# A change to a kernel

A Trainium2 kernel in raw Bass. Each change is traced through the code before it is run; then its result is given, and at the end why.

## The inputs

From the reference program:

~~~python
kernel_name = 'mk_decoder_postln_d1_seqx_r8_e6f4ec'
~~~

The reference program's inputs, by name, type and shape:

~~~text
x: float32 [8, 100, 512]
ctx_4096: float32 [8, 1444, 512]
L0_attn_Lambda_ri: float32 [64, 2]
L0_attn_p_ri: float32 [64, 2]
L0_attn_q_ri: float32 [64, 2]
L0_attn_Vc_ri: float32 [64, 64, 2]
L0_attn_Ct_ri: float32 [1, 64, 2]
L0_attn_Bp: float32 [64, 1]
L0_attn_D: float32 [1]
L0_attn_log_step: float32 [1]
L0_xattn_Wq: float32 [512, 4096]
L0_xattn_Wk: float32 [512, 512]
L0_xattn_Wv: float32 [512, 512]
L0_xattn_Wo: float32 [4096, 512]
L0_ffn_w1: float32 [1376, 512]
L0_ffn_w3: float32 [1376, 512]
L0_ffn_w2: float32 [512, 1376]
L0_ffn_lora_A1: float32 [16, 512]
L0_ffn_lora_B1: float32 [1376, 16]
L0_ffn_lora_A3: float32 [16, 512]
L0_ffn_lora_B3: float32 [1376, 16]
L0_ffn_lora_A2: float32 [16, 1376]
L0_ffn_lora_B2: float32 [512, 16]
~~~

## The kernel

This version passes the check below. Parts that the changes do not touch are left out, as marked.

~~~python
import math
from contextlib import ExitStack
import numpy as np
import concourse.bass as bass
from concourse import mybir
FP32 = mybir.dt.float32
FP16 = mybir.dt.float16
BF16 = mybir.dt.bfloat16
ALU = mybir.AluOpType
ACT = mybir.ActivationFunctionType
AX = mybir.AxisListType
B, TOK, DM = 8, 100, 512
# ... lines 13 to 15 left out
NH, NKV, HD = 32, 4, 128
# ... lines 17 to 19 left out
KC = DM // 128
EPS = 1e-5
# ... lines 22 to 29 left out
SX = 32.0
SW = 512.0
SQ = 32.0
SP_LOG2 = 13
SO = 256.0
SG = 64.0
SR = 1024.0
def ch_rows(c):
    return 128 if c < NCH - 1 else LASTK
def split_chain(eng, sem):
    count = [0]
    def link(ins):
        count[0] += 1
# ... lines 43 to 59 stand in the diff
        sem = lambda n: ctx.enter_context(nc.semaphore(n))
        ident = sb("a_ident", [128, 128])
        lam, pq, ct = sb("lam", [NST, 2]), sb("pq", [NST, 2, 2]), sb("ct", [NST, 2])
        vc, bp = sb("vc", [NST, NST, 2]), sb("bp", [NST, NST])
        vcb, bpair = sb("vcb", [NST, NST, 2]), sb("bpair", [NST, 2, 2])
        bswap = sb("bswap", [NST, 2, 2])
        num, numx = sb("num", [NST, 2, 2, 2]), sb("numx", [NST, 2, 2, 2])
        ls, alpha, nlam, alr = sb("ls", [NST, 1]), sb("alpha", [NST, 1]), sb("nlam", [NST, 2]), sb("alr", [NST, 1])
        els = sb("els", [NST, 1])
        omega = sb("omega", [NST, 3, DM])
        dre, dim, tmpa, tmpb = (sb(f"s4_{n}", [NST, DM]) for n in ("dre", "dim", "ta", "tb"))
        rre, rim = sb("s4_rre", [NST, DM]), sb("s4_rim", [NST, DM])
        ksum = sb("ksum", [128, KC, 4, 2])
        wpl = sb("wpl", [128, 2, KC])
        cx = [sb(f"cx{i}", [128, 2, KC]) for i in range(8)]
        cxt = sb("cxt", [128, 2, KC])
        bfly, bt = sb("bfly", [128, 2, 4]), sb("bt", [128, 4, 2])
        dft = sb("dft", [128, 2, DM])
        krow = sb("krow", [1, 128 + DM])
        toep = sb("toep", [128, DM])
# ... lines 80 to 88 stand in the diff
        qst = sb("qst", [128, 2, B, GQ], FP16)
        ring = ctx.enter_context(nc.psum_tensor("a_ring", [128, 2, 2, 512], FP32))
        pmisc = ctx.enter_context(nc.psum_tensor("a_misc", [128, 4, 512], FP32))
        names = ("xr_done", "x_in", "param_in", "table_in", "dft_in", "alpha_exp", "dve_chain", "res_done", "ksum_mm",
                 "bfly_done", "kt_mm", "krow_done", "krow_out", "toep_in", "xT_mm", "xT_done", "y_mm", "y_used",
                 "sqrt_in", "sqrt_out", "x1_done", "x1T_mm", "ring_hi", "ring_free", "x1_out",
                 "wsplit_hi", "wsplit_done", "q_mm", "wq_in0", "wq_in1", "store0", "store1")
        s = {n: sem("a_" + n) for n in names}
        wq_in = (s["wq_in0"], s["wq_in1"])
        stores = (s["store0"], s["store1"])
        wq_v = dram["wq"].rearrange("(c p) n -> p c n", c=KC)
        qd = dram["q_d"].rearrange("l (b k) p n -> l k p b n", k=NKV)
        def qst_half(part, h, hf):
            return qst[:, part, 4 * hf:4 * hf + 4, h * TOK:(h + 1) * TOK]
        def ring_half(h, hf):
            return ring[:, h % 2, hf, 0:TH].rearrange("p (b n) -> p b n", n=TOK)
        def x1t_lo(V, dve, b):
            dve.wait_ge(s["ring_hi"], b + 1)
            V.scalar_tensor_tensor(x1t[:, 1, :, b * TOK:(b + 1) * TOK], ring[:, b % 2, 0, :].rearrange("p (c n) -> p c n", c=KC)[:, :, 0:TOK],
                                   SX, x1t[:, 0, :, b * TOK:(b + 1) * TOK], ALU.mult, ALU.subtract).then_inc(s["ring_free"], 1)
        def q_schedule(eng, split, evac):
            def group(j, last=False):
                split(j, 1)
                for h in range(4):
                    evac(j, h)
                if not last:
# ... lines 115 to 121 stand in the diff
        def x1t_hi(A, act, b):
            act.wait_ge(s["x1T_mm"], b + 1)
            A.mul(x1t[:, 0, :, b * TOK:(b + 1) * TOK],
                  ring[:, b % 2, 0, :].rearrange("p (c n) -> p c n", c=KC)[:, :, 0:TOK], SX).then_inc(s["ring_hi"], 1)
        block = ctx.enter_context(nc.Block())
        @block.sync
        def _(sp):
            sp.dma_start(vc[:], dram["vc"]).then_inc(s["param_in"], 16)
            for dst, src in ((lam[:], dram["lam"]), (pq[:, 0, :], dram["p"]), (pq[:, 1, :], dram["q"]),
                             (ct[:], dram["ct"][0])):
                sp.dma_start(dst, src).then_inc(s["param_in"], 16)
            sp.dma_start(bp[:], dram["bp"].rearrange("k o -> o k").to_broadcast([NST, NST])).then_inc(s["param_in"], 16)
            sp.dma_start(ls[:], dram["ls"][None, :].to_broadcast([NST, 1])).then_inc(s["param_in"], 16)
            sp.dma_start(dsk[:], dram["dskip"][None, :].to_broadcast([TOK, 1])).then_inc(s["param_in"], 16)
            sp.dma_start(omega[:], dram["omega"][None, :, :].to_broadcast([NST, 3, DM])).then_inc(s["table_in"], 16)
            sp.dma_start(ident[:], dram["ident"]).then_inc(s["x_in"], 16)
            sp.dma_start(xs[:], dram["x"].rearrange("b t d -> t b d")).then_inc(s["x_in"], 16)
# ... lines 139 to 145 left out
            sp.dma_start(toep[:], bass.AP(dram["kpad"].tensor, 1, [[1, 128], [1, DM]])).then_inc(s["toep_in"], 16)
            for b in range(B):
                sp.wait_ge(s["x1_done"], b + 1)
                sp.dma_start(dram["x1_d"][:, b, :], x1[:, b, :]).then_inc(s["x1_out"], 16)
            sp.wait_ge(s["ring_free"], B)
            for part in range(2):
                sp.dma_start(dram["x1t_d"][part], x1t[:, part]).then_inc(stores[part], 16)
            def group(j, last=False):
# ... lines 154 to 157 left out
                for tl in range(2):
                    sp.wait_ge(s["ring_free"], B + G * j + 4 * tl + 4)
# ... lines 160 to 169 left out
        def _(dve):
# ... lines 171 to 174 left out
            link(V.tensor_reduce(bpair[:, 0, :], vcb[:].rearrange("n k c -> n c k"), AX.X, ALU.add))
# ... lines 176 to 178 left out
            for a, src in enumerate((ct[:], pq[:, 1, :])):
                link(V.tensor_scalar(num[:, a], bpair[:], src[:, 0:1], None, ALU.mult))
                link(V.scalar_tensor_tensor(num[:, a], bswap[:], src[:, 1:2], num[:, a], ALU.mult, ALU.add))
# ... lines 182 to 186 left out
            link(V.tensor_tensor(alr[:], alpha[:], lam[:, 0:1], ALU.add))
            link(V.tensor_scalar(dsk1[:], dsk[:], 1.0, None, ALU.add))
# ... lines 189 to 191 left out
            link(V.scalar_tensor_tensor(tmpa[:], sin, nlam[:, 1:2], tmpa[:], ALU.mult, ALU.add))
            link(V.scalar_tensor_tensor(dre[:], one_p, nlam[:, 0:1], tmpa[:], ALU.mult, ALU.add))
            link(V.tensor_scalar(tmpb[:], sin, alr[:], None, ALU.mult))
            link(V.scalar_tensor_tensor(dim[:], one_p, nlam[:, 1:2], tmpb[:], ALU.mult, ALU.add))
            link(V.tensor_tensor(tmpa[:], dre[:], dre[:], ALU.mult))
            link(V.tensor_tensor(tmpb[:], dim[:], dim[:], ALU.mult))
            link(V.tensor_tensor(tmpa[:], tmpa[:], tmpb[:], ALU.add))
# ... lines 199 to 202 left out
            link(V.tensor_copy(ksum[:], pmisc[:, 0, 0:KC * 8].rearrange("p (c v r) -> p c v r", c=KC, v=4)))
            dve.wait_ge(s["dft_in"], 32)
            kv = [ksum[:, :, v, :].rearrange("p c r -> p r c") for v in range(4)]
            def cmul(dst, a, b):
                link(V.tensor_tensor(dst[:, 0, :], a[:, 0, :], b[:, 0, :], ALU.mult))
                link(V.tensor_tensor(cxt[:, 0, :], a[:, 1, :], b[:, 1, :], ALU.mult))
                link(V.tensor_tensor(dst[:, 0, :], dst[:, 0, :], cxt[:, 0, :], ALU.subtract))
                link(V.tensor_tensor(dst[:, 1, :], a[:, 0, :], b[:, 1, :], ALU.mult))
                link(V.tensor_tensor(cxt[:, 1, :], a[:, 1, :], b[:, 0, :], ALU.mult))
                link(V.tensor_tensor(dst[:, 1, :], dst[:, 1, :], cxt[:, 1, :], ALU.add))
            wk11, k0110, nume, quot = cx[0], cx[1], cx[2], cx[3]
            cmul(wk11, wpl[:], kv[3])
            link(V.tensor_scalar(wk11[:, 0, :], wk11[:, 0, :], 1.0, None, ALU.add))
# ... lines 216 to 219 left out
            link(V.tensor_tensor(inv[:, 0, :], sq[:, 0, :], sq[:, 1, :], ALU.add))
# ... lines 221 to 225 left out
            link(V.tensor_tensor(at[:], kv[0], quot[:], ALU.subtract))
            s02, d02, s13, d13 = (bt[:, i, :] for i in range(4))
            link(V.tensor_tensor(s02, at[:, :, 0], at[:, :, 2], ALU.add))
            link(V.tensor_tensor(d02, at[:, :, 0], at[:, :, 2], ALU.subtract))
            link(V.tensor_tensor(s13, at[:, :, 1], at[:, :, 3], ALU.add))
            link(V.tensor_tensor(d13, at[:, :, 1], at[:, :, 3], ALU.subtract))
            link(V.tensor_tensor(bfly[:, :, 0], s02, s13, ALU.add))
            link(V.tensor_tensor(bfly[:, :, 2], s02, s13, ALU.subtract))
            link(V.tensor_tensor(bfly[:, 0, 1:2], d02[:, 0:1], d13[:, 1:2], ALU.subtract))
            link(V.tensor_tensor(bfly[:, 1, 1:2], d02[:, 1:2], d13[:, 0:1], ALU.add))
            link(V.tensor_tensor(bfly[:, 0, 3:4], d02[:, 0:1], d13[:, 1:2], ALU.add))
            link(V.tensor_tensor(bfly[:, 1, 3:4], d02[:, 1:2], d13[:, 0:1], ALU.subtract))
            V.memset(krow[0:1, 0:128], 0.0).then_inc(s["bfly_done"], 1)
# ... lines 239 to 260 stand in the diff
                    lo = V.scalar_tensor_tensor(qst_half(1, h, hf), ring_half(h, hf), SQ / (SX * SW), qst_half(0, h, hf),
                                                ALU.mult, ALU.subtract)
                lo.then_inc(s["ring_free"], 1)
            q_schedule(dve, split_lo, evac)
        @block.scalar
        def _(act):
            A = nc.scalar
            act.wait_ge(s["param_in"], 16 * 8)
            A.activation(els[:], ls[:], ACT.Exp, scale=-1.0).then_inc(s["alpha_exp"], 1)
            act.wait_ge(s["x_in"], 32)
            for b in range(B):
                A.copy(xr[:, b, :], xs[:, b, ::-1]).then_inc(s["xr_done"], 1)
            for b in range(B):
# ... lines 274 to 288 stand in the diff
                    act.wait_ge(stores[h // 4], 16 + 32 * j)
                for hf in range(2):
                    hi = A.mul(qst_half(0, h, hf), ring_half(h, hf), SQ / (SX * SW))
                hi.then_inc(s["ring_hi"], 1)
            q_schedule(act, split_hi, evac)
        @block.tensor
        def _(pe):
            T = nc.tensor
            pe.wait_ge(s["x_in"], 32)
            for b in range(B):
                pe.wait_ge(s["xr_done"], b + 1)
                if b >= 2:
                    pe.wait_ge(s["xT_done"], b - 1)
                for c in range(KC):
                    mm = T.transpose(ring[:, b % 2, 1, 128 * c:128 * c + TOK], xr[:, b, DM - 128 * (c + 1):DM - 128 * c], ident[0:TOK, 0:TOK])
                mm.then_inc(s["xT_mm"], 1)
            pe.wait_ge(s["res_done"], 1)
            for c in range(KC):
                out = pmisc[:, 0, 8 * c:8 * (c + 1)]
# ... lines 308 to 311 left out
            for r in range(4):
                out = pmisc[0:1, 1, 128 * r:128 * (r + 1)]
                for part in range(2):
                    mm = T.matmul(out, bfly[:, part, r:r + 1], dft[:, part, r:DM:4], start=(part == 0), stop=(part == 1))
            mm.then_inc(s["kt_mm"], 1)
            pe.wait_ge(s["toep_in"], 16)
            pe.wait_ge(s["xT_done"], B)
            def x1_transpose(b):
                pe.wait_ge(s["x1_done"], b + 1)
                if b >= 2:
                    pe.wait_ge(s["ring_free"], b - 1)
# ... lines 323 to 338 stand in the diff
                    if h % 4 == 0:
                        pe.wait_ge(s["wsplit_done"], 2 * j + tl + 1)
                    pe.wait_ge(s["ring_free"], B + G * j + h - 1)
                    w0 = 128 * (h % 4)
                    for hf in range(2):
                        n = 0
                        for wp, xp in ((0, 0), (0, 1), (1, 0)):
                            for c in range(KC):
                                mm = T.matmul(ring[:, h % 2, hf, 0:TH], wq16[:, tl, wp, c, w0:w0 + 128],
                                              x1t[:, xp, c, TH * hf:TH * (hf + 1)], start=(n == 0), stop=(n == 11))
                                n += 1
                    mm.then_inc(s["q_mm"], 1)
            with pe.Fori(0, NKV - 1) as j:
                heads(j)
            heads(NKV - 1)
PARTS = ((0, 0), (0, 1), (1, 0))
NTASK0 = NCT + NCH + 4
def batch_tasks(has_next):
    keys = lambda nxt, h: [("K", nxt, h, i) for i in range(4)]
    if not has_next:
        return [keys(0, 1), keys(0, 2), keys(0, 3), []]
    tt = [("T", 1, 0, i) for i in range(NCT)]
    vv = [("V", 1, 0, i) for i in range(NCH)]
    k1, k2, k3, k4 = keys(0, 1), keys(0, 2), keys(0, 3), keys(1, 0)
    return [k1 + [tt[0], vv[0], tt[1], tt[2], vv[1], tt[3], tt[4], tt[5]],
            k2[0:3] + [vv[2], k2[3], tt[6], tt[7], vv[3], tt[8], tt[9], vv[4], tt[10], tt[11]],
# ... lines 365 to 394 left out
def attention(nc, dram):
    with ExitStack() as ctx:
        sb = lambda n, s, d=FP32: ctx.enter_context(nc.sbuf_tensor(n, s, d))
# ... lines 398 to 402 left out
        cnat = sb("cnat", [128, 3, DM])
# ... lines 404 to 417 left out
        misc = ctx.enter_context(nc.psum_tensor("misc", [128, 2, 512], FP32))
# ... lines 419 to 431 left out
        def task_bank(task, n):
            kind, nxt, h, i = task
            bank = misc[:, (NTASK0 + n) % 2, :]
            if kind == "K":
                return bank[:, 0:KT_N]
            if kind == "V":
                return bank[0:ch_rows(i), :]
            r = min(128, CTX - 128 * i)
            return bank.rearrange("p (c n) -> p c n", c=KC)[:, :, 0:r]
        def task_dst(task, bpar, hpar, part):
            kind, nxt, h, i = task
            if kind == "K":
                return kt[:, hpar, part, KT_N * i:KT_N * (i + 1)]
            if kind == "V":
# ... lines 446 to 448 left out
        def task_scale(task):
            return SX if task[0] == "T" else SQ / (SX * SW)
# ... lines 451 to 519 left out
        def _(pe):
            T = nc.tensor
            def do_task(task, n, idx, bpar, hpar, waits=()):
                kind, nxt, h, i = task
# ... lines 524 to 529 left out
                if kind == "T":
                    for c in range(KC):
                        mm = T.transpose(misc[:, (NTASK0 + n) % 2, 128 * c:128 * (c + 1)], cnat[:, i % 3, 128 * c:128 * (c + 1)], ident[:])
                else:
                    k = 0
                    for wp, xp in PARTS:
                        for c in range(KC):
                            if kind == "K":
# ... lines 538 to 563 left out
            for n, task in enumerate(prologue_tasks):
                kind, i = task[0], task[3]
                waits = []
                if kind == "T":
                    waits.append((cn_in[i % 3], 16 * (i // 3 + 1)))
                elif kind == "V":
# ... lines 570 to 581 left out
            def body(it, plan, last):
                base = NTASK0 + NTASK * it
                for st in range(8):
                    bb, h, gs = st // 4, st % 4, 8 * it + st
                    final = last and st == 7
                    def side(k, tasks, nst):
                        task, n = tasks[k]
                        nbb, kind, i = nst // 4, task[0], task[3]
# ... lines 590 to 592 left out
                        if kind == "T":
                            waits.append((cn_in[i % 3], 64 * nb + 16 * (i // 3 + 1)))
                        if kind == "V":
# ... lines 596 to 598 left out
                        if kind == "K" and task[1] == 1 and i == 0:
# ... lines 600 to 665 left out
        def _(act):
            A = nc.scalar
            def hi(task, n, idx, bpar, hpar):
                act.wait_ge(s["task_mm"], idx + 1)
                A.mul(task_dst(task, bpar, hpar, 0), task_bank(task, n), task_scale(task)).then_inc(s["task_hi"], 1)
            def copy_scores(gs, c):
                act.wait_ge(s["s_mm"], NCH * gs + c + 1)
                r = ch_rows(c)
                A.copy(two(sc[0:r, c, :]), pair[0:r, c % 2, :, 0:HALF]).then_inc(s["s_copied"], 1)
            for w in range(2):
                act.wait_ge(s[("wk_in", "wv_in")[w]], 16)
                A.mul((wk16, wv16)[w][:, 0], w32[:, w], SW).then_inc(s["w_hi"], 1)
# ... lines 678 to 683 left out
            def body(it, plan, last):
                base = NTASK0 + NTASK * it
                for st in range(8):
# ... lines 687 to 691 left out
                    def output_high(st):
                        act.wait_ge(s["on_done"], 8 * it + st + 1)
                        act.wait_ge(outs[st % 2], 16 + 32 * (4 * it + st // 2))
                        A.copy(ost[:, st % 2, 0, :], o32[:]).then_inc(s["o_hi"], 1)
                    def p_high(c):
                        r = ch_rows(c)
                        act.wait_ge(s["exp_done"], NCH * gs + c + 1)
                        A.copy(p_part(0, c, 0, r, 0, GQ), p32[0:r, c % 4, :]).then_inc(s["p_hi"], 1)
# ... lines 700 to 704 left out
                    A.copy(two(mb[:]), pair[:, 0, :, 0:HALF]).then_inc(s["mb_copied"], 1)
                    for c in range(NCH):
# ... lines 707 to 712 left out
                        A.activation(p32[0:r, c % 4, :], sc[0:r, c, :], ACT.Exp, bias=ebias[0:r, :],
                                     scale=1.0 / (SQ * SQ * math.sqrt(HD))).then_inc(s["exp_done"], 1)
# ... lines 715 to 727 left out
                    A.mul(two(o32[:]), pv[:, :, 0:HALF], SO / (2.0 ** SP_LOG2 * SQ * SR)).then_inc(s["o_copied"], 1)
# ... lines 729 to 741 left out
        def _(dve):
            V = nc.vector
            def lo(task, n, idx, bpar, hpar):
                dve.wait_ge(s["task_hi"], idx + 1)
                V.scalar_tensor_tensor(task_dst(task, bpar, hpar, 1), task_bank(task, n), task_scale(task),
                                       task_dst(task, bpar, hpar, 0), ALU.mult, ALU.subtract).then_inc(s["task_lo"], 1)
# ... lines 748 to 758 left out
            for w in range(2):
                dve.wait_ge(s["w_hi"], w + 1)
                w16 = (wk16, wv16)[w]
                V.scalar_tensor_tensor(w16[:, 1].rearrange("p c n -> p (c n)"), w32[:, w].rearrange("p c n -> p (c n)"), SW,
                                       w16[:, 0].rearrange("p c n -> p (c n)"), ALU.mult, ALU.subtract).then_inc(s["w_lo"], 1)
# ... lines 764 to 768 left out
            def body(it, plan, last):
                base = NTASK0 + NTASK * it
                for st in range(8):
# ... lines 772 to 778 left out
                    def subtract(c):
                        r = ch_rows(c)
                        V.tensor_tensor(sc[0:r, c, :], sc[0:r, c, :], mb[0:r, :], ALU.subtract).then_inc(s["sub_done"], 1)
                    def p_low(c):
                        r = ch_rows(c)
                        dve.wait_ge(s["p_hi"], NCH * gs + c + 1)
                        V.tensor_tensor(p_part(1, c, 0, r, 0, GQ), p32[0:r, c % 4, :], p_part(0, c, 0, r, 0, GQ), ALU.subtract).then_inc(s["p_lo"], 1)
                    def reciprocals(gs):
# ... lines 787 to 791 left out
                        V.scalar_tensor_tensor(rl[:], r32[:], SR, rh[:], ALU.mult, ALU.subtract).then_inc(s["r_done"], 1)
                    def normalise(gs):
                        dve.wait_ge(s["rb_mm"], gs + 1)
                        V.tensor_tensor(two(o32[:]), two(o32[:]), pv[:, :, 0:HALF], ALU.mult).then_inc(s["on_done"], 1)
# ... lines 796 to 800 left out
                    V.tensor_tensor(ml[:], m32[:], mh[:], ALU.subtract).then_inc(s["m_done"], 1)
# ... lines 802 to 806 left out
                    for c in range(AHEAD):
                        subtract(c)
                    for c in range(NCH):
                        if c + AHEAD < NCH:
                            subtract(c + AHEAD)
# ... lines 812 to 815 left out
                        if c == 0 and st > 0:
                            normalise(gs - 1)
# ... lines 818 to 830 left out
                    if st == 7:
                        reciprocals(gs)
                        normalise(gs)
# ... lines 834 to 837 left out
        def _(pool):
            P = nc.gpsimd
            def output_low(it, st):
                pool.wait_ge(s["o_hi"], 8 * it + st + 1)
                P.tensor_tensor(ost[:, st % 2, 1, :], o32[:], ost[:, st % 2, 0, :], ALU.subtract).then_inc(s["o_lo"], 1)
            def body(it):
                for st in range(8):
                    gs = 8 * it + st
                    for c in range(1, NCH):
# ... lines 847 to 851 left out
                        P.tensor_tensor(acc[0:r, :], p32[0:r, 0, :] if c == 1 else acc[0:r, :], p32[0:r, c % 4, :], ALU.add).then_inc(s["acc_done"], 1)
                        if c in POOL_LOW:
                            pool.wait_ge(s["p_hi"], NCH * gs + c + 1)
                            P.tensor_tensor(p_part(1, c, 0, r, 0, GQ), p32[0:r, c % 4, :], p_part(0, c, 0, r, 0, GQ), ALU.subtract).then_inc(s["p_lo_pool"], 1)
# ... lines 856 to 876 left out
def ffn_phase(nc, dram):
    with ExitStack() as ctx:
        sb = lambda n, s, d=FP32: ctx.enter_context(nc.sbuf_tensor(n, s, d))
# ... lines 880 to 883 left out
        w2t = sb("w2t", [128, 2, HT, DM], FP16)
        rows = sb("rows_c", [128, B * DM])
        xr = rows[0:TOK, :].rearrange("p (b n) -> p b n", b=B)
        cols = sb("cols_c", [128, 2 * KC * NTOK], FP16)
        xt16 = cols[:].rearrange("p (l c n) -> p l c n", l=2, c=KC)
        o_n, wo_n = B * GQ, GH * DM
        natural = max(2 * HT * DM + KC * HID + HID, o_n + wo_n + 2 * G * DM + KC * NTOK)
# ... lines 891 to 894 left out
        wn13 = take(0, 2 * HT * DM).rearrange("p (w t n) -> p w t n", w=2, t=HT)
        wn2 = take(2 * HT * DM, KC * HID).rearrange("p (t n) -> p t n", t=KC)
        la2 = region[0:STK, 2 * HT * DM + KC * HID:2 * HT * DM + KC * HID + HID]
        la13 = sb("la13", [STK, 2, DM])
        b3_n, b1_n = 3 * HT * STK, 3 * HT * RANK
        bn3 = rows[:, 0:b3_n].rearrange("p (w t n) -> p w t n", w=3, t=HT)
        bn = rows[:, b3_n:b3_n + b1_n].rearrange("p (w t n) -> p w t n", w=3, t=HT)
        a13s = cols[0:STK, 0:2 * DM].rearrange("p (w n) -> p w n", w=2)
        a2s, bs = cols[0:STK, 2 * DM:2 * DM + HID], cols[0:STK, 2 * DM + HID:2 * DM + 2 * HID]
        o_at, wo_at = (natural, 0), (natural + o_n, o_n)
        o16 = [take(at, o_n).bitcast(FP16).rearrange("p (l b n) -> p l b n", l=2, b=B) for at in o_at]
        wo32 = [take(at, wo_n).rearrange("p (g n) -> p g n", g=GH) for at in wo_at]
        w0 = o_n + wo_n
        wo16 = take(w0, 2 * G * DM).bitcast(FP16).rearrange("p (s l g n) -> p s l g n", s=2, l=2, g=G)
        att = take(w0 + 2 * G * DM, KC * NTOK).rearrange("p (c n) -> p c n", c=KC)
        assert w0 + 2 * G * DM + KC * NTOK <= natural
        g16 = flat16[:, 0:2 * HT * NTOK].rearrange("p (l t n) -> p l t n", l=2, t=HT)
# ... lines 912 to 920 stand in the diff
                 "x2T_mm", "x2T_hi", "x2T_done", "sqrt_in", "sqrt_out", "chain", "h_mm", "silu", "g_done", "g_hi", "g_lo",
                 "y_mm", "y_used", "y_done", "out_done")
        s = {n: sem("c_" + n) for n in names}
        w_in = (s["w1_in"], s["w3_in"], s["w2_in"])
        wf_in, wr_in = (s["w1_first"], s["w3_first"]), (s["w1_rest"], s["w3_rest"])
        wo_in, o_in = (s["wo_in0"], s["wo_in1"]), (s["o_in0"], s["o_in1"])
        NP = len(PREP)
        hi_count = [sum(t[0] in "BX" for t in PREP[:n + 1]) for n in range(NP)]
        def stacks(w):
            return (la13[:, w, :], a13s[:, w, :]) if w < 2 else (la2, a2s)
        def b_columns(w, i):
            return 512 * i, min(512 * i + 512, HID if w < 2 else DM)
        def x_operands(w, t):
            r = h_rows(t)
            if w < 2:
                return (lambda bank: bank.rearrange("p (c n) -> p c n", c=KC)[:, :, 0:r]), (lambda part: w13t[:, w, part, :, 128 * t:128 * t + r])
            return (lambda bank: bank[0:r, :]), (lambda part: w2t[0:r, part, t, :])
        block = ctx.enter_context(nc.Block())
        @block.sync
        def _(sp):
# ... lines 941 to 962 left out
            def load_wo(half, sl):
                sp.dma_start(wo32[sl], wo_v[bass.ds(half, 1)].rearrange("k p g n -> (k p) g n")).then_inc(wo_in[sl], 16)
# ... lines 965 to 969 left out
            sp.dma_start(xr, dram["x1_d"]).then_inc(s["x1_in"], 16)
# ... lines 971 to 981 left out
            for b in range(B):
                sp.wait_ge(s["y_done"], b + 1)
                sp.dma_start(dram["out"][b], xr[:, b, :]).then_inc(s["out_done"], 16)
            sp.wait_ge(s["out_done"], 16 * B)
        @block.tensor
        def _(pe):
# ... lines 988 to 990 left out
            for n, (kind, w, i) in enumerate(PREP):
                if n >= 8:
                    pe.wait_ge(s["prep_done"], n - 7)
                bank = ps[:, n % 8, :]
                if kind == "B":
                    if i == 0:
                        pe.wait_ge(s["b_wide"], 3 * w + 3)
                    for t in range(4 * i, min(4 * i + 4, HT if w < 2 else KC)):
                        r = h_rows(t) if w < 2 else 128
                        mm = T.transpose(bank[0:STK, 128 * (t % 4):128 * (t % 4) + r], bn3[0:r, w, t, :], ident[0:r, 0:r])
                elif kind == "E":
# ... lines 1002 to 1004 left out
                    if w < 2:
                        mm = T.matmul(bank[0:h_rows(i), :], bs[:, 128 * i:128 * i + h_rows(i)], a13s[:, w, :], start=True, stop=True)
                    else:
                        t, cut = i
                        c0, c1 = HCUTS[cut]
                        mm = T.matmul(bank[:, 0:c1 - c0], bs[:, 128 * t:128 * (t + 1)], a2s[:, c0:c1], start=True, stop=True)
                else:
                    r = h_rows(i)
                    if w < 2:
                        pe.wait_ge(s["prep_done"], PREP.index(("E", w, i)) + 1)
                        for c in range(KC):
                            mm = T.transpose(bank[:, 128 * c:128 * c + r], wn13[0:r, w, i, 128 * c:128 * (c + 1)], ident[0:r, 0:r])
                    else:
                        pe.wait_ge(s["prep_done"], last[("E", 2)] + 1)
                        for t in range(KC):
                            mm = T.transpose(bank[0:r, 128 * t:128 * (t + 1)], wn2[:, t, 128 * i:128 * i + r], ident[:])
                last[(kind, w)] = n
# ... lines 1022 to 1024 left out
            def edge(stop):
                for k in range(8):
                    mm = T.matmul(ps[:, k, 0:TH], zrow[:, 0:128], zrow[:, 0:TH], start=not stop, stop=stop)
                return mm
            edge(False)
            def body(j):
                for sl in range(2):
                    pe.wait_ge(o_in[sl], 32 * j + 32)
                    for g in range(G):
                        if g % GH == 0:
                            pe.wait_ge(s["wo_lo"], 4 * j + 2 * sl + g // GH + 1)
                        for m in range(KC):
                            for wp, op in PARTS:
                                for hf in range(2):
                                    mm = T.matmul(ps[:, 2 * m + hf, 0:TH], wo16[:, sl, wp, g, 128 * m:128 * (m + 1)],
                                                  o16[sl][:, op, 4 * hf:4 * hf + 4, TOK * g:TOK * (g + 1)], start=False, stop=False)
                    mm.then_inc(s["wo_mm"], 1)
            with pe.Fori(0, NKV // 2) as j:
                body(j)
            edge(True).then_inc(s["proj_mm"], 1)
            pe.wait_ge(s["att_done"], 2 * KC)
            def x2_turn(b):
                pe.wait_ge(s["x2_done"], b + 1)
                if b >= 2:
                    pe.wait_ge(s["x2T_done"], b - 1)
# ... lines 1050 to 1064 stand in the diff
                if t >= 2:
                    pe.wait_ge(s["g_done"], t - 1)
                for w in range(2):
                    for n, (wp, xp) in enumerate(PARTS):
                        for c in range(KC):
                            for hf in range(2):
                                mm = T.matmul(ps[0:r, k0 + 2 * w + hf, 0:TH], w13t[:, w, wp, c, 128 * t:128 * t + r],
                                              xt16[:, xp, c, TH * hf:TH * (hf + 1)], start=(n == 0 and c == 0), stop=(n == 2 and c == KC - 1))
                mm.then_inc(s["h_mm"], 1)
            pe.wait_ge(s["g_lo"], HT)
            for b in range(B):
                if b >= 2:
                    pe.wait_ge(s["y_used"], b - 1)
                for n, (gp, wp) in enumerate(PARTS):
                    for t in range(HT):
                        r = h_rows(t)
                        mm = T.matmul(ps[0:TOK, b % 2, :], g16[0:r, gp, t, TOK * b:TOK * (b + 1)], w2t[0:r, wp, t, :],
                                      start=(n == 0 and t == 0), stop=(n == 2 and t == HT - 1))
                mm.then_inc(s["y_mm"], 1)
        @block.scalar
        def _(act):
            A = nc.scalar
            for n, (kind, w, i) in enumerate(PREP):
                bank = ps[:, n % 8, :]
                if kind == "B":
                    if i == 0:
# ... lines 1091 to 1093 left out
                        A.mul(a16, a32, SW).then_inc(s["a_hi"], 1)
                    c0, c1 = b_columns(w, i)
                    act.wait_ge(s["prep_mm"], n + 1)
                    A.mul(bs[:, c0:c1], bank[0:STK, 0:c1 - c0], SW).then_inc(s["prep_hi"], 1)
                elif kind == "X":
                    src, dst = x_operands(w, i)
                    act.wait_ge(s["prep_mm"], n + 1)
                    A.mul(dst(0), src(bank), SW).then_inc(s["prep_hi"], 1)
            act.wait_ge(s["prep_done"], NP)
            for half in range(2 * NKV):
                kv, st = half // 2, half % 2
                act.wait_ge(wo_in[st], 16 * kv + 16)
                if kv >= 2:
                    act.wait_ge(s["wo_mm"], kv - 1)
                A.mul(wo16[:, kv % 2, 0, GH * st:GH * (st + 1)], wo32[st], SW).then_inc(s["wo_hi"], 1)
            act.wait_ge(s["proj_mm"], 1)
            for k in range(2 * KC):
                A.mul(att[:, k // 2, TH * (k % 2):TH * (k % 2 + 1)], ps[:, k, 0:TH], 1.0 / (SO * SW)).then_inc(s["att_done"], 1)
            def x2t_hi(b):
# ... lines 1113 to 1124 stand in the diff
                A.copy(g16[0:r, 0, t, :], g32[0:r, t % 2, :]).then_inc(s["g_hi"], 1)
            for t in range(HT):
                r, k0 = h_rows(t), 4 * (t % 2)
                act.wait_ge(s["h_mm"], t + 1)
                A.activation(sg[0:r, t % 2, :].rearrange("p (a n) -> p a n", a=2), ps[0:r, k0:k0 + 2, 0:TH], ACT.Silu,
                             scale=1.0 / (SX * SW)).then_inc(s["silu"], 1)
                if t >= 1:
# ... lines 1132 to 1138 stand in the diff
            V = nc.vector
            link = split_chain(dve, s["chain"])
            V.memset(rows[:, 0:b3_n + b1_n], 0.0).then_inc(s["zeroed"], 1)
            V.memset(la13[:], 0.0).then_inc(s["zeroed"], 1)
            V.memset(la2, 0.0).then_inc(s["zeroed"], 1)
            V.memset(zrow[:], 0.0).then_inc(s["zrow_set"], 1)
            def widen(w):
                nt = HT if w < 2 else KC
                dve.wait_ge(w_in[w], 80)
                for k in range(3):
                    V.tensor_copy(bn3[:, w, 0:nt, 32 * k:32 * k + RANK], bn[:, w, 0:nt, :]).then_inc(s["b_wide"], 1)
            dve.wait_ge(s["zeroed"], 3)
            widen(0)
            for n, (kind, w, i) in enumerate(PREP):
                bank = ps[:, n % 8, :]
                if kind == "B":
                    if i == 0:
                        a32, a16 = stacks(w)
                        dve.wait_ge(s["a_hi"], w + 1)
                        V.scalar_tensor_tensor(a16[32:64, :], a32[32:64, :], SW, a16[32:64, :], ALU.mult, ALU.subtract).then_inc(s["a_lo"], 1)
                    c0, c1 = b_columns(w, i)
                    dve.wait_ge(s["prep_hi"], hi_count[n])
                    V.scalar_tensor_tensor(bs[64:STK, c0:c1], bank[64:STK, 0:c1 - c0], SW, bs[64:STK, c0:c1],
                                           ALU.mult, ALU.subtract).then_inc(s["prep_done"], 1)
                elif kind == "E":
                    dve.wait_ge(s["prep_mm"], n + 1)
                    if w < 2:
                        if i in (0, 4):
                            dve.wait_ge((wf_in, wr_in)[i // 4][w], (16, 32)[i // 4])
                        wn, pr = wn13[0:h_rows(i), w, i, :], bank[0:h_rows(i), :]
                    else:
                        c0, c1 = HCUTS[i[1]]
                        wn, pr = wn2[:, i[0], c0:c1], bank[:, 0:c1 - c0]
                    V.scalar_tensor_tensor(wn, pr, LORA / (SW * SW), wn, ALU.mult, ALU.add).then_inc(s["prep_done"], 1)
                    if i == 6 and w < 2:
                        widen(w + 1)
                else:
                    src, dst = x_operands(w, i)
                    dve.wait_ge(s["prep_hi"], hi_count[n])
                    V.scalar_tensor_tensor(dst(1), src(bank), SW, dst(0), ALU.mult, ALU.subtract).then_inc(s["prep_done"], 1)
            for half in range(2 * NKV):
                kv, st = half // 2, half % 2
                dve.wait_ge(s["wo_hi"], half + 1)
                V.scalar_tensor_tensor(wo16[:, kv % 2, 1, GH * st:GH * (st + 1)].rearrange("p g n -> p (g n)"),
                                       wo32[st].rearrange("p g n -> p (g n)"), SW,
                                       wo16[:, kv % 2, 0, GH * st:GH * (st + 1)].rearrange("p g n -> p (g n)"),
                                       ALU.mult, ALU.subtract).then_inc(s["wo_lo"], 1)
            def x2t_lo(b):
                dve.wait_ge(s["x2T_hi"], b + 1)
# ... lines 1188 to 1206 stand in the diff
                V.tensor_tensor(g16[0:r, 1, t, :], g32[0:r, t % 2, :], g16[0:r, 0, t, :], ALU.subtract).then_inc(s["g_lo"], 1)
            for t in range(HT):
                r, k0 = h_rows(t), 4 * (t % 2)
                dve.wait_ge(s["silu"], t + 1)
                if t >= 2:
                    dve.wait_ge(s["g_lo"], t - 1)
                V.scalar_tensor_tensor(g32[0:r, t % 2, :].rearrange("p (a n) -> p a n", a=2), ps[0:r, k0 + 2:k0 + 4, 0:TH],
                                       SG / (SX * SW), sg[0:r, t % 2, :].rearrange("p (a n) -> p a n", a=2),
                                       ALU.mult, ALU.mult).then_inc(s["g_done"], 1)
                if t >= 1:
# ... lines 1217 to 1223 stand in the diff
    dram["x1_d"] = scratch("x1_d", (TOK, B, DM))
    dram["x1t_d"] = scratch("x1t_d", (2, 128, KC, NTOK), FP16)
    dram["q_d"] = scratch("q_d", (2, B * NKV, 128, GQ), FP16)
    dram["o_d"] = scratch("o_d", (2, NKV, B, 128, GQ), FP16)
    s4_and_queries(nc, dram)
    attention(nc, dram)
    ffn_phase(nc, dram)
_INS = {"x": "x", "ctx_4096": "ctx", "L0_attn_Lambda_ri": "lam", "L0_attn_p_ri": "p", "L0_attn_q_ri": "q",
        "L0_attn_Vc_ri": "vc", "L0_attn_Ct_ri": "ct", "L0_attn_Bp": "bp", "L0_attn_D": "dskip",
        "L0_attn_log_step": "ls", "L0_xattn_Wq": "wq", "L0_xattn_Wk": "wk", "L0_xattn_Wv": "wv", "L0_xattn_Wo": "wo",
        "L0_ffn_w1": "w1", "L0_ffn_w3": "w3", "L0_ffn_w2": "w2", "L0_ffn_lora_A1": "la1", "L0_ffn_lora_B1": "lb1",
        "L0_ffn_lora_A3": "la3", "L0_ffn_lora_B3": "lb3", "L0_ffn_lora_A2": "la2", "L0_ffn_lora_B2": "lb2"}
def shape_tables():
    m = np.arange(DM)
    th = 2 * np.pi * m / DM
# ... lines 1239 to 1241 left out
    ang = 2 * np.pi * np.outer(np.arange(128), m) / DM
    dft = np.stack([np.cos(ang), -np.sin(ang)], axis=1) * (2.0 / DM)
    return {"omega": omega.astype(np.float32), "wpl": wpl.astype(np.float32), "dft": dft.astype(np.float32),
            "ident": np.eye(128, dtype=np.float32)}
def kernel(**inputs):
# ... lines 1247 to 1253 left out
    for short, a in given.items():
        a = _np.ascontiguousarray(a)
        arrays[f"in_{short}_dram"] = a
        dram[short] = nc.dram_tensor(f"in_{short}_dram", a.shape, _mybir.dt.from_np(a.dtype), kind="ExternalInput").ap()
    dram["out"] = nc.dram_tensor("out_0_dram", (B, TOK, DM), FP32, kind="ExternalOutput").ap()
# ... lines 1259 to 1261 left out
~~~

## The check

Each version is built for the chip and then run in the instruction-level simulator with its race detector on. The run must end, and the outputs must be finite and agree with the reference within bounds. A version can fail by a data race, a semaphore race, a deadlock, NaN or inf, wrong values, a read of memory that it has not written, or a refusal by the build. The simulator fills memory that was never written with NaN and refuses most reads of bytes that still belong to an earlier tile.

## Change 1, to the kernel above

~~~diff
--- before.py
+++ after.py
@@ -43,17 +43,21 @@
         ins.then_inc(sem, 1)
         eng.wait_ge(sem, count[0])
     return link
-def layernorm_rows(nc, dve, act_sqrt_ready, act_sqrt_done, link, z, stats, mv, var_eps, std, rstd, tmp, n):
-    link(nc.vector.bn_stats(stats, z))
+def row_statistics(nc, link, rows, stats, mv):
+    link(nc.vector.bn_stats(stats, rows))
     link(nc.vector.bn_aggr(mv, stats))
-    nc.vector.tensor_scalar(var_eps, mv[:, 1:2], EPS, None, ALU.add).then_inc(act_sqrt_ready, 1)
-    dve.wait_ge(act_sqrt_done, n + 1)
+def reciprocal_deviations(nc, dve, sqrt_in, sqrt_out, link, mv, var_eps, std, rstd, tmp, n):
+    nc.vector.tensor_scalar(var_eps, mv, EPS, None, ALU.add).then_inc(sqrt_in, 1)
+    dve.wait_ge(sqrt_out, n + 1)
     link(nc.vector.reciprocal(rstd, std))
     link(nc.vector.tensor_tensor(tmp, rstd, rstd, ALU.mult))
-    dve.wait_ge(act_sqrt_ready, n + 1)
+    dve.wait_ge(sqrt_in, n + 1)
     link(nc.vector.tensor_tensor(tmp, tmp, var_eps, ALU.mult))
     link(nc.vector.tensor_scalar(tmp, tmp, -0.5, 1.5, ALU.mult, ALU.add))
     link(nc.vector.tensor_tensor(rstd, rstd, tmp, ALU.mult))
+HB = B // 2
+MAKE_AND_TURN = [("make", b) for b in range(HB + 2)] + [("turn", 0), ("make", HB + 2), ("turn", 1), ("make", HB + 3)] + \
+                [("turn", b) for b in range(2, B)]
 def s4_and_queries(nc, dram):
     with ExitStack() as ctx:
         sb = lambda n, s, d=FP32: ctx.enter_context(nc.sbuf_tensor(n, s, d))
@@ -80,9 +84,8 @@
         dsk, dsk1 = sb("dsk", [TOK, 1]), sb("dsk1", [TOK, 1])
         xs, xr, x1 = (sb(n, [TOK, B, DM]) for n in ("xs", "xr", "x1"))
         xt = sb("xt", [128, KC, NTOK])
-        z = sb("z", [TOK, 2, DM])
-        stats, mv, ve, std = sb("stats", [TOK, 6]), sb("mv", [TOK, B, 2]), sb("ve", [TOK, B]), sb("std", [TOK, B])
-        rstd, tmp1 = sb("rstd", [TOK, B]), sb("tmp1", [TOK, 1])
+        stats, mv, ve, std = sb("stats", [TOK, B, 6]), sb("mv", [TOK, B, 2]), sb("ve", [TOK, B]), sb("std", [TOK, B])
+        rstd, tmp1 = sb("rstd", [TOK, B]), sb("tmp1", [TOK, B])
         x1t = sb("x1t", [128, 2, KC, NTOK], FP16)
         wq32 = sb("wq32", [128, 2, KC, 512])
         wq16 = sb("wq16", [128, 2, 2, KC, 512], FP16)
@@ -115,7 +118,6 @@
                     split(j + 1, 0)
                 for h in range(4, G):
                     evac(j, h)
-            split(0, 0)
             with eng.Fori(0, NKV - 1) as j:
                 group(j)
             group(NKV - 1, last=True)
@@ -239,22 +241,28 @@
             dve.wait_ge(s["kt_mm"], 1)
             V.tensor_copy(krow[0:1, 128:].rearrange("o (u r) -> o u r", r=4),
                           pmisc[0:1, 1, :].rearrange("o (r u) -> o u r", r=4)).then_inc(s["krow_done"], 1)
-            for b in range(B):
-                dve.wait_ge(s["y_mm"], b + 1)
-                V.scalar_tensor_tensor(z[:, b % 2], xs[:, b, :], dsk1[:], pmisc[0:TOK, 2 + b % 2, :],
-                                       ALU.mult, ALU.add).then_inc(s["y_used"], 1)
-                dve.wait_ge(s["y_used"], b + 1)
-                layernorm_rows(nc, dve, s["sqrt_in"], s["sqrt_out"], link, z[:, b % 2], stats[:], mv[:, b, :],
-                               ve[:, b:b + 1], std[:, b:b + 1], rstd[:, b:b + 1], tmp1[:], b)
-                V.tensor_scalar(x1[:, b, :], z[:, b % 2], mv[:, b, 0:1], rstd[:, b:b + 1],
-                                ALU.subtract, ALU.mult).then_inc(s["x1_done"], 1)
-                if b >= 1:
-                    x1t_lo(V, dve, b - 1)
-            x1t_lo(V, dve, B - 1)
             def split_lo(j, tl):
                 dve.wait_ge(s["wsplit_hi"], 2 * j + tl + 1)
                 V.scalar_tensor_tensor(wq16[:, tl, 1].rearrange("p c n -> p (c n)"), wq32[:, tl].rearrange("p c n -> p (c n)"), SW,
                                        wq16[:, tl, 0].rearrange("p c n -> p (c n)"), ALU.mult, ALU.subtract).then_inc(s["wsplit_done"], 1)
+            split_lo(0, 0)
+            for half in range(2):
+                b0, b1 = HB * half, HB * (half + 1)
+                for b in range(b0, b1):
+                    dve.wait_ge(s["y_mm"], b + 1)
+                    V.scalar_tensor_tensor(xs[:, b, :], xs[:, b, :], dsk1[:], pmisc[0:TOK, 2 + b % 2, :],
+                                           ALU.mult, ALU.add).then_inc(s["y_used"], 1)
+                    dve.wait_ge(s["y_used"], b + 1)
+                    row_statistics(nc, link, xs[:, b, :], stats[:, b, :], mv[:, b, :])
+                    if half:
+                        x1t_lo(V, dve, b - HB)
+                reciprocal_deviations(nc, dve, s["sqrt_in"], s["sqrt_out"], link, mv[:, b0:b1, 1], ve[:, b0:b1],
+                                      std[:, b0:b1], rstd[:, b0:b1], tmp1[:, b0:b1], half)
+                for b in range(b0, b1):
+                    V.tensor_scalar(x1[:, b, :], xs[:, b, :], mv[:, b, 0:1], rstd[:, b:b + 1],
+                                    ALU.subtract, ALU.mult).then_inc(s["x1_done"], 1)
+            for b in range(HB, B):
+                x1t_lo(V, dve, b)
             def evac(j, h):
                 dve.wait_ge(s["ring_hi"], B + G * j + h + 1)
                 for hf in range(2):
@@ -274,15 +282,16 @@
                 act.wait_ge(s["xT_mm"], b + 1)
                 A.copy(xt[:, :, b * TOK:(b + 1) * TOK],
                        ring[:, b % 2, 1, :].rearrange("p (c n) -> p c n", c=KC)[:, :, 0:TOK]).then_inc(s["xT_done"], 1)
-            for b in range(B):
-                act.wait_ge(s["sqrt_in"], b + 1)
-                A.activation(std[:, b:b + 1], ve[:, b:b + 1], ACT.Sqrt).then_inc(s["sqrt_out"], 1)
-                if b >= 1:
-                    x1t_hi(A, act, b - 1)
-            x1t_hi(A, act, B - 1)
             def split_hi(j, tl):
                 act.wait_ge(wq_in[tl], 16 * j + 16)
                 A.mul(wq16[:, tl, 0], wq32[:, tl], SW).then_inc(s["wsplit_hi"], 1)
+            split_hi(0, 0)
+            for half in range(2):
+                b0, b1 = HB * half, HB * (half + 1)
+                act.wait_ge(s["sqrt_in"], half + 1)
+                A.activation(std[:, b0:b1], ve[:, b0:b1], ACT.Sqrt).then_inc(s["sqrt_out"], 1)
+                for b in range(b0, b1):
+                    x1t_hi(A, act, b)
             def evac(j, h):
                 act.wait_ge(s["q_mm"], G * j + h + 1)
                 if h % 4 == 0:
@@ -323,16 +332,16 @@
                 for c in range(KC):
                     mm = T.transpose(ring[:, b % 2, 0, 128 * c:128 * c + TOK], x1[:, b, 128 * c:128 * (c + 1)], ident[0:TOK, 0:TOK])
                 mm.then_inc(s["x1T_mm"], 1)
-            for b in range(B):
+            for kind, b in MAKE_AND_TURN:
+                if kind == "turn":
+                    x1_transpose(b)
+                    continue
                 if b >= 2:
                     pe.wait_ge(s["y_used"], b - 1)
                 for c in range(KC):
                     mm = T.matmul(pmisc[0:TOK, 2 + b % 2, 128 * c:DM], xt[:, c, b * TOK:(b + 1) * TOK],
                                   toep[:, 0:DM - 128 * c], start=(c == 0), stop=(c == KC - 1))
                 mm.then_inc(s["y_mm"], 1)
-                if b >= 1:
-                    x1_transpose(b - 1)
-            x1_transpose(B - 1)
             def heads(j):
                 for h in range(G):
                     tl = h // 4
@@ -912,9 +921,8 @@
         a = HT * NTOK
         sg = region[:, a:a + 2 * NTOK].rearrange("p (s n) -> p s n", s=2)
         g32 = region[:, a + 2 * NTOK:a + 4 * NTOK].rearrange("p (s n) -> p s n", s=2)
-        z = sb("z_c", [TOK, 2, DM])
-        stats, mv, ve, std = sb("stats_c", [TOK, 6]), sb("mv_c", [TOK, 2 * B, 2]), sb("ve_c", [TOK, 2 * B]), sb("std_c", [TOK, 2 * B])
-        rstd, tmp1 = sb("rstd_c", [TOK, 2 * B]), sb("tmp1_c", [TOK, 1])
+        stats, mv, ve, std = sb("stats_c", [TOK, B, 6]), sb("mv_c", [TOK, 2 * B, 2]), sb("ve_c", [TOK, 2 * B]), sb("std_c", [TOK, 2 * B])
+        rstd, tmp1 = sb("rstd_c", [TOK, 2 * B]), sb("tmp1_c", [TOK, 2 * B])
         ps = ctx.enter_context(nc.psum_tensor("ps_c", [128, 8, 512], FP32))
         names = ("w1_in", "w2_in", "w3_in", "w1_first", "w1_rest", "w3_first", "w3_rest", "id_in", "zeroed", "b_wide", "a_hi", "a_lo", "x1_in", "prep_mm", "prep_hi", "prep_done", "zrow_set", "wo_in0", "wo_in1",
                  "o_in0", "o_in1", "wo_hi", "wo_lo", "wo_mm", "proj_mm", "att_done", "turn_mm", "turn_used", "x2_done",
@@ -1050,15 +1058,15 @@
                 for c in range(KC):
                     mm = T.transpose(ps[:, 2 + b % 2, 128 * c:128 * c + TOK], xr[:, b, 128 * c:128 * (c + 1)], ident[0:TOK, 0:TOK])
                 mm.then_inc(s["x2T_mm"], 1)
-            for b in range(B):
+            for kind, b in MAKE_AND_TURN:
+                if kind == "turn":
+                    x2_turn(b)
+                    continue
                 if b >= 2:
                     pe.wait_ge(s["turn_used"], b - 1)
                 for c in range(KC):
                     mm = T.transpose(ps[0:TOK, b % 2, 128 * c:128 * (c + 1)], att[:, c, TOK * b:TOK * (b + 1)], ident[:])
                 mm.then_inc(s["turn_mm"], 1)
-                if b >= 1:
-                    x2_turn(b - 1)
-            x2_turn(B - 1)
             pe.wait_ge(s["x2T_done"], B)
             for t in range(HT):
                 r, k0 = h_rows(t), 4 * (t % 2)
@@ -1113,12 +1121,12 @@
                 act.wait_ge(s["x2T_mm"], b + 1)
                 A.mul(xt16[:, 0, :, b * TOK:(b + 1) * TOK],
                       ps[:, 2 + b % 2, :].rearrange("p (c n) -> p c n", c=KC)[:, :, 0:TOK], SX).then_inc(s["x2T_hi"], 1)
-            for b in range(B):
-                act.wait_ge(s["sqrt_in"], b + 1)
-                A.activation(std[:, b:b + 1], ve[:, b:b + 1], ACT.Sqrt).then_inc(s["sqrt_out"], 1)
-                if b >= 1:
-                    x2t_hi(b - 1)
-            x2t_hi(B - 1)
+            for half in range(2):
+                b0, b1 = HB * half, HB * (half + 1)
+                act.wait_ge(s["sqrt_in"], half + 1)
+                A.activation(std[:, b0:b1], ve[:, b0:b1], ACT.Sqrt).then_inc(s["sqrt_out"], 1)
+                for b in range(b0, b1):
+                    x2t_hi(b)
             def g_high(t):
                 r = h_rows(t)
                 act.wait_ge(s["g_done"], t + 1)
@@ -1132,7 +1140,7 @@
                     g_high(t - 1)
             g_high(HT - 1)
             for b in range(B):
-                act.wait_ge(s["sqrt_in"], B + b + 1)
+                act.wait_ge(s["sqrt_in"], 2 + b + 1)
                 A.activation(std[:, B + b:B + b + 1], ve[:, B + b:B + b + 1], ACT.Sqrt).then_inc(s["sqrt_out"], 1)
         @block.vector
         def _(dve):
@@ -1188,19 +1196,27 @@
                 V.scalar_tensor_tensor(xt16[:, 1, :, b * TOK:(b + 1) * TOK],
                                        ps[:, 2 + b % 2, :].rearrange("p (c n) -> p c n", c=KC)[:, :, 0:TOK], SX,
                                        xt16[:, 0, :, b * TOK:(b + 1) * TOK], ALU.mult, ALU.subtract).then_inc(s["x2T_done"], 1)
-            def normalise(n, b, ready, used, bank, scale, done):
+            def add_rows(b, ready, used, scale):
                 dve.wait_ge(ready, b + 1)
-                V.scalar_tensor_tensor(z[:, b % 2], bank, scale, xr[:, b, :], ALU.mult, ALU.add).then_inc(used, 1)
+                V.scalar_tensor_tensor(xr[:, b, :], ps[0:TOK, b % 2, :], scale, xr[:, b, :], ALU.mult, ALU.add).then_inc(used, 1)
                 dve.wait_ge(used, b + 1)
-                layernorm_rows(nc, dve, s["sqrt_in"], s["sqrt_out"], link, z[:, b % 2], stats[:], mv[:, n, :],
-                               ve[:, n:n + 1], std[:, n:n + 1], rstd[:, n:n + 1], tmp1[:], n)
-                V.tensor_scalar(xr[:, b, :], z[:, b % 2], mv[:, n, 0:1], rstd[:, n:n + 1], ALU.subtract, ALU.mult).then_inc(done, 1)
+            def deviations(n0, n1, n):
+                reciprocal_deviations(nc, dve, s["sqrt_in"], s["sqrt_out"], link, mv[:, n0:n1, 1], ve[:, n0:n1],
+                                      std[:, n0:n1], rstd[:, n0:n1], tmp1[:, n0:n1], n)
+            def normalise(b, n, done):
+                V.tensor_scalar(xr[:, b, :], xr[:, b, :], mv[:, n, 0:1], rstd[:, n:n + 1], ALU.subtract, ALU.mult).then_inc(done, 1)
             dve.wait_ge(s["x1_in"], 16)
-            for b in range(B):
-                normalise(b, b, s["turn_mm"], s["turn_used"], ps[0:TOK, b % 2, :], 1.0, s["x2_done"])
-                if b >= 1:
-                    x2t_lo(b - 1)
-            x2t_lo(B - 1)
+            for half in range(2):
+                for b in range(HB * half, HB * (half + 1)):
+                    add_rows(b, s["turn_mm"], s["turn_used"], 1.0)
+                    row_statistics(nc, link, xr[:, b, :], stats[:, b, :], mv[:, b, :])
+                    if half:
+                        x2t_lo(b - HB)
+                deviations(HB * half, HB * (half + 1), half)
+                for b in range(HB * half, HB * (half + 1)):
+                    normalise(b, b, s["x2_done"])
+            for b in range(HB, B):
+                x2t_lo(b)
             def g_low(t):
                 r = h_rows(t)
                 dve.wait_ge(s["g_hi"], t + 1)
@@ -1217,7 +1233,12 @@
                     g_low(t - 1)
             g_low(HT - 1)
             for b in range(B):
-                normalise(B + b, b, s["y_mm"], s["y_used"], ps[0:TOK, b % 2, :], 1.0 / (SG * SW), s["y_done"])
+                if b == 0:
+                    dve.wait_ge(s["x2_done"], B)
+                add_rows(b, s["y_mm"], s["y_used"], 1.0 / (SG * SW))
+                row_statistics(nc, link, xr[:, b, :], stats[:, b, :], mv[:, B + b, :])
+                deviations(B + b, B + b + 1, 2 + b)
+                normalise(b, B + b, s["y_done"])
 def build(nc, dram):
     scratch = lambda n, s, d=FP32: nc.dram_tensor(n, s, d).ap()
     dram["kpad"] = scratch("kpad", (1, 128 + DM))
~~~

### Trace

1. The diff, hunk by hunk.
   - Helpers: `layernorm_rows` splits into `row_statistics` and `reciprocal_deviations`; new `HB = 4` and `MAKE_AND_TURN` (make 0..5, turn 0, make 6, turn 1, make 7, turn 2..7).
   - Phase one buffers: `z` goes; `stats` becomes [TOK, B, 6], `tmp1` [TOK, B].
   - `q_schedule`: `split(0, 0)` leaves it.
   - DVE: `split_lo(0, 0)` moves ahead of the row loop; rows go in two halves, in place in `xs`; semaphores y_used, sqrt_in/out, x1_done, ring_free, wsplit_done.
   - ACT: `split_hi(0, 0)` moves ahead of the square roots; two four-column roots, then `x1t_hi`.
   - PE: makes and turns follow `MAKE_AND_TURN`; banks pmisc 2, 3 and ring[.., 0].
   - FFN: the same buffers, PE order, ACT halves and DVE halves; the last layernorm's roots wait for `2 + b + 1`.

2. Operands of the helper. `mv[:, b0:b1, 1]` is [100, 4] at step 2, and `ve`, `std`, `rstd` and `tmp1` slices are [100, 4]. All are SBUF with partitions from dim 0. `mv` is complete because both bn instructions go through `link`. `tmp1` has B columns (2B in the FFN), so 4:8 fits. The formula is unchanged per column.

3. In-place `xs`. Could the DVE overwrite `xs[:, b, :]` while ACT still reads it for `xr`? The DVE waits `y_mm >= b + 1`; PE reaches its first make only after `xr_done` of all eight rows and `pe.wait_ge(s["xT_done"], B)`. The ACT reads precede. The read by `bn_stats` follows `dve.wait_ge(s["y_used"], b + 1)`, so the same-engine dependency has its wait.

4. Does the new PE order deadlock? Makes 0..5 need y_used up to 4, which half 0's four adds give. DVE then raises sqrt_in to 1; ACT answers; x1_done becomes 4. Turn 0 runs after make 5. DVE b=4 waits y_mm 5 (met), raises y_used to 5, then `x1t_lo(0)` waits ring_hi 1, which follows turn 0. Make 6 needs y_used 5: met; turn 1 has no ring wait. DVE b=5 gives y_used 6, so make 7 goes; `x1t_lo(1)` follows turn 1. Turn 2 needs ring_free 1, turn 3 needs 2: met. After `x1t_lo(3)`, sqrt_in reaches 2; ACT is past `x1t_hi(3)` and serves it. x1_done reaches 8; turns 4..7 need ring_free 3..6. No cycle.

5. Could the moved split block? `split_hi(0, 0)` waits wq_in0 >= 16. The SP issue of that first load is in left-out lines; in the passing code it is only known to occur before `split(0, 0)` needs it. The printed lines do not place it, so this stays open as a lesser doubt. On the compute side, ACT reaches it after the xT copies, which depend only on PE and `xr`, so DVE's `split_lo(0, 0)` gets wsplit_hi 1. Counts 2j+tl+1 still run 1, 2, 3, ...

6. Waits that went with the old position of `split(0, 0)`. Formerly the DVE ran `x1t_lo(B - 1)` and then, in `q_schedule`, `split(0, 0)`. So wsplit_done >= 1 came after every write of `x1t`. Now `split_lo(0, 0)` comes before the first row. Who relied on this?
   PE `heads(0)`, h = 0, after turn 7: `pe.wait_ge(s["wsplit_done"], 2 * j + tl + 1)` is 1, met long ago. `pe.wait_ge(s["ring_free"], B + G * j + h - 1)` is 8 + 0 + 0 - 1 = 7. ring_free gains one per `x1t_lo`, so 7 means rows 0..6 have finished, not row 7.

7. Which bytes does h = 0 read? hf = 0 reads columns 0:400, rows 0..3. hf = 1 reads `x1t[:, xp, c, 400:800]` for xp 0 and 1, which includes 700:800, row b = 7.
   Writers of those columns: ACT `x1t_hi(7)`, after x1T_mm 8, and DVE `x1t_lo(7)`, after ring_hi 8. PE itself raises x1T_mm to 8 with turn 7, and then waits for nothing that either writer signals afterwards. Is there another wait between? Turn 7 asks x1_done 8 and ring_free 6; the `heads` lines are printed whole and hold only the two waits of step 6. Nothing there mentions ring_hi. The wait for ring_free 8 comes at h = 1, after the h = 0 matmuls have been issued.
   So the PE read of `x1t[:, 0 and 1, :, 700:800]` is unordered with the ACT write and with the DVE write. The Trainium skill's big-picture page says engines run in parallel and that unsynchronised access to the same memory is a hazard.

8. Would timing hide it? The twelve hf = 0 matmuls come first and may leave time for hi and lo, so values could come out right. That closes no ordering: the pair stays unordered for a detector that follows semaphores. A late write would also expose never-written bytes to the matmul, but the race is the primary fault.

9. Ring banks at h = 0. It writes ring[:, 0, 0:2], while row 7 is read from ring[:, 1, 0]. Row 6's bank is freed by ring_free 7. No bank conflict.

10. FFN, PE side. `pe.wait_ge(s["x2T_done"], B)` stands explicitly before the h matmuls, so the matching hazard is absent there. The make/turn schedule has the same counts as step 4, with turn_used and x2T_done.

11. FFN, DVE side. The in-place add into `xr` for the last layernorm follows y_mm, hence PE is past the x2 turns; `dve.wait_ge(s["x2_done"], B)` orders the engine's own writes. sqrt_in reaches 2 in the halves; then DVE passes n = 2 + b and ACT waits 2 + b + 1: 3..10 on both sides.

12. Weighing. The only firm fault is step 7: moving the first split took away the one wait that told PE row 7 of `x1t` was written, leaving ring_free 7 where 8 is needed. It exists on every schedule as a missing order. The unseen wq load is a minor doubt about a hang. The version is expected to fail with a data race on `x1t` between PE and ACT/DVE.

Verdict before the run: it fails with a data race (chance of passing: 6 in 100).

### Result

The version failed with a data race.

~~~text
RaceCondition: Single-core race (core 0)
READ(x1t) without proper synchronization with prior op WRITE(x1t) which is Activation instruction #28, but this READ is only synchronized with Activation instructions through #27.
Prior Instruction I-546 : ACT Activation wait:S[a_x1T_mm]>=8 out=[dt.float16@x1t_set+700:[[6400, 128], [800, 4], [1, 100]]] in=[dt.float32@a_ring_set+1024:[[2048, 128], [128, 4], [1, 100]], 0, 32, 0] func=ActivationFunctionType.Identity  update:S[a_ring_hi]++1
Current Instruction I-824 :  PE Matmult out=[dt.float32@a_ring_set+512:[[2048, 128], [1, 400]]] in=[dt.float16@x1t_set+400:[[6400, 128], [1, 400]], dt.float16@wq16_set:[[8192, 128], [1, 128]]] start_tensor_calc=True stop_tensor_calc=False tile_size=(128, 128) tile_position=(0, 0) 
~~~

## Trying a fix

Step 7 found it: I-546 is `x1t_hi(7)` (Activation #28, columns from 700), I-824 the h = 0, hf = 1 matmul reading 400:800. `ring_free` 7 reaches only #27, `x1t_hi(6)`. PE needs `ring_free` B before `heads`; `x2T_done` already does this in the FFN.

~~~diff
--- before.py
+++ after.py
@@ -343,4 +343,5 @@
                                   toep[:, 0:DM - 128 * c], start=(c == 0), stop=(c == KC - 1))
                 mm.then_inc(s["y_mm"], 1)
+            pe.wait_ge(s["ring_free"], B)
             def heads(j):
                 for h in range(G):
~~~

The eighth `ring_free` comes from `x1t_lo(7)`, which waits for `ring_hi` 8 from `x1t_hi(7)`, so both writes precede every head matmul. Both need only turn 7, issued before the new wait, so no cycle arises, and no count or space changes. The failing run reached h = 0, so the early weight split did not block there. What remains is a later fault that the stop hid. Chance of passing: 90 in 100.

The patched version passed the check.

The run confirms that the added wait closes the reported race and that no later fault stops the check; the patched version was not run on a chip. The patch cures the fault and keeps the early weight split and the halves. It gives up one overlap: the twelve hf = 0 matmuls of head 0 read rows 0 to 3, yet now wait for row 7 too.

## Why change 1 failed

A wait on a semaphore covers only what the producer did, or had itself waited for, before the increment that it counts. Before the change, `split_lo(0, 0)` followed `x1t_lo(B - 1)` on the DVE, so the first `wsplit_done` also told PE that all of `x1t` was written; once the split moved up, it no longer did. The Trainium skill's architecture page calls unsynchronised access by independent engines a real hazard, so a chip could read stale bytes; timing might hide it (not run).

The trace in hindsight. The forecast of a data race was right. Steps 6 and 7 decided it, and they hold. Step 5 rested on left-out lines, the issue of the first wq load; the patched version, which keeps `split_hi(0, 0)` early, finished without a hang, which settles that doubt in the simulator. The FFN checks of steps 10 and 11 agree with that run too, since the patched version leaves those lines alone. The DVE half of step 7 is not named in the message; the wait added for `ring_free` orders it as well.

To carry over. When a producer step is moved earlier on its engine, list what its semaphore implied about everything issued before it, and recount the consumer's remaining waits at the first loop trip, where an offset such as `h - 1` leaves one row uncovered.
